# A change to a kernel

A Trainium2 kernel in raw Bass. Each change is traced through the code before it is run; then its result is given, and at the end why.

## The inputs

The reference program's inputs, by name, type and shape:

~~~text
x: float32 [8, 512, 256]
ctx_1024: float32 [8, 512, 256]
mask_BxS2_ff0: float32 [8, 512]
mask_Bx1xS_if1: int32 [8, 1, 512]
g_xattn: float32 [2]
g_ffn: float32 [2]
L0_xattn_Wq: float32 [256, 256]
L0_xattn_bq: float32 [256]
L0_xattn_Wk: float32 [256, 256]
L0_xattn_bk: float32 [256]
L0_xattn_Wv: float32 [256, 256]
L0_xattn_bv: float32 [256]
L0_xattn_Wp: float32 [256, 256]
L0_xattn_bp: float32 [256]
L0_ffn_gate_weight: float32 [32, 256]
L0_ffn_gate_up_proj: float32 [32, 384, 256]
L0_ffn_down_proj: float32 [32, 256, 192]
L1_xattn_Wq: float32 [256, 256]
L1_xattn_bq: float32 [256]
L1_xattn_Wk: float32 [256, 256]
L1_xattn_bk: float32 [256]
L1_xattn_Wv: float32 [256, 256]
L1_xattn_bv: float32 [256]
L1_xattn_Wo: float32 [256, 256]
L1_xattn_bo: float32 [256]
L1_ffn_wg: float32 [256, 8]
L1_ffn_w1: float32 [8, 256, 1024]
L1_ffn_b1: float32 [8, 1024]
L1_ffn_w2: float32 [8, 1024, 256]
L1_ffn_b2: float32 [8, 256]
~~~

## The kernel

This version passes the check below. Parts that the changes do not touch are left out, as marked.

~~~python
from contextlib import ExitStack
import concourse.bass as bass
from concourse import mybir
from concourse.alu_op_type import AluOpType as ALU
F32 = mybir.dt.float32
BF16 = mybir.dt.bfloat16
U32 = mybir.dt.uint32
I32 = mybir.dt.int32
ACT = mybir.ActivationFunctionType
AX = mybir.AxisListType
P = 128
B, S, D = 8, 512, 256
T = B * S
HEADS, DH = 16, 16
NT = S // P
NC = D // P
GROUPS = HEADS // 4
# ... lines 18 to 23 stand in the diff
STACK = DH * len(Q_TERM)
E0, CAP0, F0, K0 = 32, 256, 192, 8
E1, CAP1, F1, K1 = 8, 1024, 1024, 2
W0 = D + E0
W1 = D + 1 + E1
SLOTS = E0 * CAP0
SPARE = CAP1
# ... lines 31 to 34 left out
        self.nc, self.ctx = nc, ctx
def sb(c, ctx, name, shape, dt=F32):
    return ctx.enter_context(c.nc.sbuf_tensor(name, shape, dt))
# ... lines 38 to 48 left out
def count(per, half, par, extra=0):
    return half * (2 * per) + (per * par + extra)
def wait(eng, sem, value):
    if isinstance(value, int) and value <= 0:
        return
    eng.wait_ge(sem, value)
# ... lines 55 to 58 left out
def pipeline(eng, n_items, prologue, iteration):
    prologue((0, 0))
    iteration((0, 0), (0, 1))
    with eng.Fori(1, n_items // 2) as it:
        iteration((it - 1, 1), (it, 0))
        iteration((it, 0), (it, 1))
    iteration((n_items // 2 - 1, 1), None)
def constants(c, g_xattn, g_ffn, table, rows1, x1, x3):
    nc, ctx = c.nc, c.ctx
    c.ident = sb(c, ctx, "ident", [P, P])
# ... lines 69 to 76 stand in the diff
    c.key0 = sb(c, ctx, "key0", [P, E0])
    c.key1 = sb(c, ctx, "key1", [P, 2, E1])
    c.eid = sb(c, ctx, "eid", [P, E1])
    c.slot_in = sb(c, ctx, "slot_in", [P, E1, CAP1 // P])
    c.slot_at = sb(c, ctx, "slot_at", [P, E1, CAP1 // P])
    c.empty0 = ctx.enter_context(nc.semaphore("empty0"))
    c.lanes = sb(c, ctx, "lanes", [P, P], BF16)
    c.tok1 = sb(c, ctx, "tok1", [P, 1])
    c.spare1 = sb(c, ctx, "spare1", [P, SLOTS // P])
# ... lines 86 to 88 left out
    c.tile_no = sb(c, ctx, "tile_no", [P, NT * (SLOTS // P)])
    with ExitStack() as tmp:
        ii = sb(c, tmp, "ii", [P, 1024], I32)
        empty = sb(c, tmp, "empty", [P, SPARE // P, W1])
        sem = lambda n: tmp.enter_context(nc.semaphore(n))
        gate_in, tables, empty_set, empty_out, iota_s, made = (
            sem(n) for n in ("gate_in", "tables", "empty_set", "empty_out", "iota_s", "made"))
# ... lines 96 to 108 left out
        def _(dve):
# ... lines 110 to 112 left out
            dve.tensor_copy(empty[:, :, D:D + 1], ii[:, 200:200 + SPARE // P].unsqueeze(2)).then_inc(empty_set, 1)
# ... lines 114 to 128 left out
        def _(pool):
            pool.iota(ii[:, 200:200 + SPARE // P], pattern=[[P, SPARE // P]], base=T, channel_multiplier=1).then_inc(iota_s, 1)
            pool.iota(ii[:, 1:1 + NT], pattern=[[P, NT]], base=0, channel_multiplier=1)
            pool.iota(ii[:, 8:8 + E0], pattern=[[-CAP0, E0]], base=int(NOWHERE0), channel_multiplier=0)
            pool.iota(ii[:, 40:56].rearrange("p (k e) -> p k e", k=2), pattern=[[-SLOTS, 2], [-CAP1, E1]],
                      base=int(NOWHERE1), channel_multiplier=0)
            pool.iota(ii[:, 256:256 + P], pattern=[[1, P]], base=0, channel_multiplier=0)
            pool.iota(ii[:, 512:512 + NT * (SLOTS // P)].rearrange("p (t h) -> p t h", t=NT), pattern=[[P, NT], [0, SLOTS // P]],
                      base=0, channel_multiplier=0)
            pool.iota(ii[:, 384:385], pattern=[[1, 1]], base=1, channel_multiplier=1)
            pool.iota(ii[:, 400:400 + SLOTS // P].rearrange("p (e s) -> p e s", e=E0), pattern=[[0, E0], [P, CAP0 // P]],
                      base=T + 1, channel_multiplier=1)
            pool.iota(ii[:, 56:64], pattern=[[1, E1]], base=0, channel_multiplier=0)
            n = CAP1 // P
            pool.iota(ii[:, 64:64 + E1 * n].rearrange("p (e s) -> p e s", e=E1),
                      pattern=[[0, E1], [P, n]], base=0, channel_multiplier=1)
            pool.iota(ii[:, 128:128 + E1 * n].rearrange("p (e s) -> p e s", e=E1),
                      pattern=[[CAP1, E1], [P, n]], base=0, channel_multiplier=1).then_inc(iota_s, 1)
# ... lines 147 to 164 stand in the diff
TRIPS = {
    0: ("c", 2, 0, 0, 0), 1: ("c", 2, 1, 0, 1),
    18: ("list", -2, 0, 0, 0), 20: ("list", -2, 0, 1, 0), 22: ("list", -2, 0, 2, 0), 24: ("list", -2, 0, 3, 0), 3: ("k", 2, 0, 0, 0), 4: ("k", 2, 0, 1, 0), 5: ("shift", 0, 1, 0, 1),
    8: ("o", -1, 3, 0, 1), 9: ("k", 2, 1, 0, 0), 11: ("n", -1, 0, 0, 1), 12: ("k", 2, 1, 1, 0), 13: ("n", -1, 1, 0, 1),
    15: ("p", -1, 0, 0, 0), 16: ("p", -1, 0, 1, 0), 19: ("p", -1, 1, 0, 1), 21: ("p", -1, 1, 1, 1),
    26: ("o", 0, 0, 0, 0), 27: ("x", 3, 0, 0, 1), 28: ("x", 3, 1, 0, 0), 32: ("v", 2, 0, 0, 1), 35: ("v", 2, 0, 1, 1),
    36: ("shift", 1, 0, 0, 0), 39: ("o", 0, 1, 0, 0), 40: ("y", -1, 0, 0, 1), 41: ("y", -1, 1, 0, 0),
# ... lines 172 to 176 left out
STEPS = 64
N_HI = SLOTS // P
def attention(c, layer, x_in, ctx_in, mask, wq, bq, wk, bk, wv, bv, wp, bp, wroute, x_out, rows,
              qk_dram, mask_dram, tot0=None, token=None):
    nc = c.nc
    causal = layer == 0
    E = E0 if layer == 0 else E1
    CAP = CAP0 if layer == 0 else CAP1
    W = W0 if layer == 0 else W1
    NSEL = 1 if layer == 0 else 2
    NK = K0 if layer == 0 else K1
    NSCAT = NT * NK
# ... lines 189 to 191 left out
    ROW_SHIFT = STACK + 3 if causal else STACK
    ROWS = ROW_SHIFT + 3
    HALF = HEADS // 2
    with ExitStack() as ctx:
        t_ = lambda name, shape, dt=F32: sb(c, ctx, f"{name}_{layer}", shape, dt)
# ... lines 197 to 210 left out
        qk = t_("qk", [P, 2, NC, S])
        parts = t_("parts", [P, 2, 3, NC, S], BF16)
        qst = [t_(f"qst{i}", [ROWS, HEADS, S], BF16) for i in range(2)]
        kst = [t_(f"kst{i}", [ROWS, HEADS, S], BF16) for i in range(2)]
        va = [t_(f"va{i}", [P, NT, HEADS, 32]) for i in range(3)]
        pt = t_("pt", [P, 8, S])
# ... lines 217 to 219 left out
        nmx = t_("nmx", [P, NT, HEADS])
        m3 = [t_(f"m3_{i}", [P, NT, 3, HALF], BF16) for i in range(2)]
        m3T = [t_(f"m3T{i}", [3 * HALF, S], BF16) for i in range(2)]
# ... lines 223 to 226 left out
        N_ROW = 2 if layer else 1
# ... lines 228 to 231 left out
        i8 = t_("i8", [P, NT, 8], U32)
        i8f = t_("i8f", [P, NT, 8])
        sel = t_("sel", [P, NSEL, NT, E], BF16)
        selsum = t_("selsum", [P, NT, E])
        pos, okay = t_("pos", [P, NSEL, NT, E]), t_("okay", [P, NSEL, NT, E])
        base = t_("base", [P, NSEL, E])
        idx = [t_(f"idx{i}", [P, NT, 8], U32) for i in range(2)]
# ... lines 239 to 248 stand in the diff
            mask3 = t_("mask3", [3, B * S], BF16)
            maskc = t_("maskc", [P, B * NT])
        bank_ = lambda n: ctx.enter_context(nc.psum_tensor(f"{n}_{layer}", [P, 512], F32))
        work = [bank_(f"work{i}") for i in range(N_BANK)]
        mxb = [bank_(f"mxb{i}") for i in range(N_MX)]
        stb = [bank_(f"stb{i}") for i in range(N_ST)]
        ob = bank_("ob")
        with ExitStack() as tmp:
# ... lines 257 to 260 left out
            bv3 = pt[:, 7, 0:NC * 3].rearrange("p (c r) -> p c r", c=NC)
            b_f = [pt[0:3, 6, 0:D], pt[0:3, 6, D:2 * D]]
            b_h = [parts[0:3, 1, r, 0, 0:D] for r in range(3)]
            if layer == 0:
                route_nat = pt[0:E0, 0, 0:D]
# ... lines 266 to 276 left out
            def _(sp):
# ... lines 278 to 294 left out
                for i in range(2):
                    sp.dma_start(kst[i][ROW_SHIFT:ROW_SHIFT + 3, :, :], ones).then_inc(w_ones, 16)
                    if causal:
                        sp.dma_start(qst[i][ROW_MASK:ROW_MASK + 3, :, :], ones).then_inc(w_ones, 16)
# ... lines 299 to 302 left out
                sp.wait_ge(w_ones, 64 if causal else 32)
            @block.tensor
            def _(pe):
# ... lines 306 to 310 left out
                else:
# ... lines 312 to 318 left out
                    pe.transpose(stb[0][:, 0:B * NT], mcol, c.ident[0:B * NT, 0:B * NT]).then_inc(w_t, 1)
# ... lines 320 to 324 left out
            def _(dve):
# ... lines 326 to 332 left out
                dve.tensor_copy(bv3, bv_s[:, :].unsqueeze(2).to_broadcast([P, NC, 3])).then_inc(bv_rdy, 1)
                if layer == 0:
                    dve.tensor_scalar(mrow, mrow, 1.0 / SCALE, None, ALU.mult).then_inc(m_rdy, 1)
                    for r in range(3):
                        dve.wait_ge(m_rdy, 1 + 2 * r)
                        dve.tensor_copy(mparts[:, r, :], mrow).then_inc(m_rdy, 1)
                        if r < 2:
                            dve.wait_ge(m_rdy, 2 + 2 * r)
                            dve.tensor_tensor(mrow, mrow, mparts[:, r, :], ALU.subtract).then_inc(m_rdy, 1)
                    dve.wait_ge(w_in, n_w)
                    dve.tensor_scalar(wp_s[:, :, :], wp_s[:, :, :], c.gates[:, 0:1], None, ALU.mult).then_inc(bv_rdy, 1)
                    dve.wait_ge(w_t, 1)
                    dve.tensor_copy(wr_s[:, :, :], work[0][:, 0:NC * E0].rearrange("p (c e) -> p c e", c=NC)).then_inc(w_put, 1)
                else:
# ... lines 347 to 352 left out
                    dve.tensor_scalar(wp_s[:, :, :], mxb[1][:, :].rearrange("p (c n) -> p c n", c=NC),
                                      c.gates[:, 1:2], None, ALU.mult).then_inc(bv_rdy, 1)
                    dve.wait_ge(w_t, 5)
                    dve.tensor_copy(maskc[:, :], stb[0][:, 0:B * NT]).then_inc(w_put, 1)
# ... lines 357 to 361 left out
                def three(dst, src):
                    for r in range(3):
                        chain(dve.tensor_copy(b_h[r], src))
                        if r < 2:
                            chain(dve.tensor_tensor(src, src, b_h[r], ALU.subtract))
                    chain(dve.tensor_scalar(dst[:, :], b_h[0], c.ident[0:3, 0:1], None, ALU.mult))
                    for r in (1, 2):
                        chain(dve.scalar_tensor_tensor(out=dst[:, :], in0=b_h[r], scalar=c.ident[0:3, r:r + 1],
                                                       in1=dst[:, :], op0=ALU.mult, op1=ALU.add))
                if layer:
                    three(bq3, b_f[1])
                chain(dve.tensor_scalar(b_f[0], b_f[0], c.gates[0:3, layer:layer + 1], None, ALU.mult))
                dve.wait_ge(bv_out, 1)
                chain(dve.tensor_tensor(b_f[0], b_f[0], ob[0:3, 0:D], ALU.add))
                three(bp3, b_f[0])
        names = ("x_in", "c_in", "res_in", "parts_out", "x_out", "scat0", "scat1", "shift_in0", "shift_in1",
                 "max_full", "max_free", "st_full", "st_free", "pt_free", "ob_evac",
# ... lines 379 to 385 stand in the diff
        stack_in = [[sem(f"stack_in{i}_{g}") for g in range(GROUPS)] for i in range(2)]
        N_STACK = 16 * (13 if causal else 12)
        block = ctx.enter_context(nc.Block())
        ITERATIONS = range(-3, B + 2)
        def item(it, k):
# ... lines 391 to 400 stand in the diff
            return kt * P if causal else 0
        def k_to(qt):
            return (qt + 1) * P if causal else S
        @block.sync
        def _(sp):
            def load_x(n):
                wait(sp, s["xn_rdy"], n)
# ... lines 408 to 415 left out
            def parts_store(n):
                sp.wait_ge(s["lo_q"], n + 1)
                sp.wait_ge(s["lo_k"], n + 1)
                for g in range(GROUPS):
                    wait(sp, stack_in[n % 2][g], N_STACK * (n // 2))
                sp.dma_start(qk_dram[n % 2].rearrange("i r (c p) s -> p (i r c) s", p=P),
                             parts[:, :, :, :, :].rearrange("p i r c s -> p (i r c) s")).then_inc(s["parts_out"], 16)
            def stack(n, g):
                par = n % 2
                sp.wait_ge(s["parts_out"], 16 * (n + 1))
                wait(sp, s["st_full"], STEPS * (n - 2) + 16 * g + 16)
                for side, dst, terms in ((0, qst, Q_TERM), (1, kst, K_TERM)):
                    for r, term in enumerate(terms):
                        sp.dma_start(dst[par][DH * r:DH * r + DH, 4 * g:4 * g + 4, :],
                                     qk_dram[par][side, term].rearrange("(h d) s -> d h s", d=DH)[:, 4 * g:4 * g + 4, :]).then_inc(stack_in[par][g], 16)
                if causal:
                    sp.dma_start(kst[par][ROW_MASK:ROW_MASK + 3, 4 * g:4 * g + 4, :],
                                 mask_dram[:, n:n + 1, :].to_broadcast([3, 4, S])).then_inc(stack_in[par][g], 16)
# ... lines 434 to 448 left out
            for it in ITERATIONS:
                prev, cur, nxt, nn, n3 = (item(it, k) for k in range(-1, 4))
# ... lines 451 to 476 left out
            sp.wait_ge(s["x_out"], 16 * B)
            if layer == 0:
                sp.wait_ge(s["row_out"], 16 * B)
                sp.wait_ge(c.empty0, 16 * len(c.spares))
        @block.tensor
        def _(pe):
# ... lines 483 to 489 left out
            def trip(kind, b, t, part):
# ... lines 491 to 493 left out
                if kind == "x" or kind == "c":
# ... lines 495 to 499 left out
                    src = xn if kind == "x" else crow
                    for i in range(NT):
                        done = pe.transpose(out[:, i * P:(i + 1) * P], src[:, i, t * P:(t + 1) * P], c.ident[:, :])
                elif kind == "q":
                    if t == 0 and part == 0:
                        pe.wait_ge(evac["x"], 2 * b + 2)
                    done = pe.matmul(out[:, :], wq_s[:, part, t * P:(t + 1) * P], xT[:, part, :],
                                     start=part == 0, stop=part == 1 and not layer)
                    if layer and part == 1:
                        done = pe.matmul(out[:, :], bq3[:, t * P:(t + 1) * P], mask3[:, b * S:(b + 1) * S], start=False, stop=True)
                elif kind == "k":
                    if t == 0 and part == 0:
                        pe.wait_ge(evac["c"], 2 * b + 2)
                    done = pe.matmul(out[:, :], wk_s[:, part, t * P:(t + 1) * P], cT[:, part, :], start=part == 0, stop=part == 1)
                elif kind == "v":
                    tt = 2 * t + part
                    for ci in range(NC):
                        done = pe.matmul(out[:, part * D:(part + 1) * D], cT[:, ci, tt * P:(tt + 1) * P], wv_s[:, ci, :],
                                         start=ci == 0, stop=ci == NC - 1)
                elif kind == "o":
                    pe.wait_ge(s["ob_evac"], 4 * b + t + 1)
                    for i in range(NT):
                        done = pe.transpose(out[:, i * P:(i + 1) * P], oT[t % 2][:, i * P:(i + 1) * P], c.ident[:, :])
                elif kind == "n":
                    if t == 0:
                        pe.wait_ge(evac["o"], 4 * b + 4)
                    for i in range(NT):
                        done = pe.transpose(out[:, i * P:(i + 1) * P], on[:, i, t * P:(t + 1) * P], c.ident[:, :])
                elif kind == "p":
# ... lines 529 to 534 left out
                    done = pe.matmul(out[:, part * D:(part + 1) * D], c.onesb[0:3, :], bp3[:, :], start=False, stop=True)
                elif kind == "y":
                    if t == 0:
                        pe.wait_ge(s["row_rdy"], b + 1)
                    for i in range(NT):
                        done = pe.transpose(out[:, i * P:(i + 1) * P], rowb[b % N_ROW][:, i, t * P:(t + 1) * P], c.ident[:, :])
                elif kind == "lg":
                    pe.wait_ge(evac["y"], 2 * b + 2)
                    for i in range(NT):
                        for ci in range(NC):
                            done = pe.matmul(out[:, i * E:(i + 1) * E], yT[:, ci, i * P:(i + 1) * P], wr_s[:, ci, :],
                                             start=ci == 0, stop=ci == NC - 1)
                elif kind == "rank":
                    pe.wait_ge(s["sel_rdy"], b + 1)
                    for k in range(NSEL):
                        for i in range(NT + 1):
                            o = (k * (NT + 1) + i) * E
                            if i < NT:
                                done = pe.matmul(out[:, o:o + E], c.before[:, :], sel[:, k, i, :], start=True, stop=i == 0)
                            for ii in range(i):
                                done = pe.matmul(out[:, o:o + E], c.onesb[:, :], sel[:, k, ii, :],
                                                 start=i == NT and ii == 0, stop=ii == i - 1)
                elif kind == "list":
                    pe.wait_ge(s["lo_rdy"], 4 * b + part + 1)
                    for k in range(8):
                        done = pe.matmul(out[:, N_HI * part:N_HI * (part + 1)], lo1[part % 2][:, k, :], hv[part % 2][:, k, :],
                                         start=k == 0, stop=k == 7)
                else:
                    pe.wait_ge(s["mrdy"], 2 * b + t + 1)
                    for qt in range(NT):
                        done = pe.matmul(out[0:3 * HALF, qt * P:(qt + 1) * P],
                                         m3[t][:, qt, :, :].rearrange("p r h -> p (r h)"), c.identb[:, :], start=True, stop=True)
                if part == 1 or kind not in TWO_PARTS:
                    done.then_inc(full[kind], 1)
            def maxima(n, u):
                par, h, qt = n % 2, u // NT, u % NT
                rows_used = STACK + 3 if causal else STACK
                if u % 16 == 0:
                    pe.wait_ge(stack_in[par][u // 16], N_STACK * (n // 2 + 1))
# ... lines 574 to 584 stand in the diff
                    pe.wait_ge(s[f"shift_in{u // 32}"], 48 * (b + 1))
# ... lines 586 to 600 stand in the diff
                for j in range(4):
                    last = pe.matmul(ob[32 * j:32 * j + 32, q0:S], va[b % 3][:, kt, 4 * g + j, :],
                                     pt[:, 4 * (kt % 2) + j, q0:S], start=kt == 0, stop=kt == NT - 1,
                                     tile_position=(0, 32 * j))
                last.then_inc(s["pt_free"], 1)
            for it in ITERATIONS:
                prev, cur, nxt = (item(it, k) for k in range(-1, 2))
                for u in range(STEPS):
# ... lines 609 to 612 left out
                    if u == 2 and prev is not None:
                        values(prev, 3, 3)
# ... lines 615 to 621 left out
        def _(act):
            def exps(b, u):
                kt = u % 16 // 4
                if u % 4 == 0:
                    wait(act, s["pt_free"], 16 * b + u // 4 - 1)
                act.wait_ge(s["st_full"], STEPS * b + u + 1)
                act.activation(pt[:, u % 8, q_from(kt):S], stb[(STEPS * b + u) % N_ST][:, q_from(kt):S], ACT.Exp, scale=SCALE).then_inc(s["st_free"], 1)
# ... lines 629 to 632 left out
            def evacuate(kind, b, t):
                src = bank_of(kind, t)
                act.wait_ge(full[kind], 2 * b + t + 1)
                if kind == "x":
                    wait(act, full["q"], 2 * b)
                    act.activation(xT[:, t, :], src[:, :], ACT.Copy).then_inc(evac["x"], 1)
                elif kind == "c":
                    wait(act, full["v"], 2 * b)
                    act.activation(cT[:, t, :], src[:, :], ACT.Copy).then_inc(evac["c"], 1)
                elif kind == "n":
                    wait(act, full["p"], 2 * b)
                    act.activation(onT[:, t, :], src[:, :], ACT.Copy).then_inc(evac["n"], 1)
                elif kind == "y":
                    wait(act, full["lg"], b)
                    act.activation(yT[:, t, :], src[:, :], ACT.Copy).then_inc(evac["y"], 1)
                elif kind == "v":
                    if t == 0 and b > 2:
                        act.wait_ge(s["pt_free"], 16 * (b - 2))
                    act.activation(va[b % 3][:, 2 * t:2 * t + 2, :, 0:DH],
                                   src[:, :].rearrange("p (t h d) -> p t h d", t=2, h=HEADS), ACT.Copy).then_inc(evac["v"], 1)
                else:
                    side = 0 if kind == "q" else 1
                    if t == 0:
                        wait(act, s["parts_out"], 16 * b)
                    if layer and side == 0:
                        hi = act.activation(parts[:, 0, 0, t, :], src[:, :], ACT.Copy)
                        done = act.activation(qk[:, 0, t, :], src[:, :], ACT.Copy)
                    else:
                        bias = (bq_s, bk_s)[side][:, t:t + 1]
                        hi = act.activation(parts[:, side, 0, t, :], src[:, :], ACT.Identity, bias=bias)
                        done = act.activation(qk[:, side, t, :], src[:, :], ACT.Identity, bias=bias)
                    if t == 1:
                        hi.then_inc(s["hi_" + kind], 1)
                    done.then_inc(evac[kind], 1)
# ... lines 667 to 673 left out
            def norm2_apply(b, i):
                if i == 0:
                    act.wait_ge(s["rstd2_rdy"], b + 1)
                    if layer:
                        wait(act, s[f"scat{b % 2}"], 16 * NSCAT * (b // 2))
                    else:
                        wait(act, s["row_out"], 16 * b)
                last = act.activation(rowb[b % N_ROW][:, i, 0:D], xres[:, i, :], ACT.Identity, bias=shift2[:, i:i + 1],
                                      scale=rstdb[:, i:i + 1])
# ... lines 683 to 687 left out
            for it in ITERATIONS:
                prev, cur, n3 = item(it, -1), item(it, 0), item(it, 3)
# ... lines 690 to 708 left out
        def _(dve):
# ... lines 710 to 713 left out
            def norm1_mean(n):
# ... lines 715 to 717 left out
                last.then_inc(s["nchain"], 1)
                dve.wait_ge(s["nchain"], (NT + 1) * (n + 1))
                dve.tensor_scalar(minus1[:, :], mv[:, :, 0], -1.0, None, ALU.mult).then_inc(s["stat_rdy"], 1)
            def middle(n, side):
                dve.wait_ge(s[("rest_q", "rest_k")[side]], n + 1)
                wait(dve, s["parts_out"], 16 * n)
                dve.tensor_copy(parts[:, side, 1, :, :], qk[:, side, :, :]).then_inc(s[("mid_q", "mid_k")[side]], 1)
# ... lines 725 to 732 stand in the diff
                if r == 0:
                    dve.wait_ge(s["max_free"], STEPS * n + 32 * hf + 32)
                    wait(dve, full["shift"], 2 * n + hf - 1)
                else:
                    dve.wait_ge(link, at)
                cast = dve.tensor_copy(m3[hf][:, :, r, :], nmx[:, :, heads])
                if r == 2:
                    cast.then_inc(s["mrdy"], 1)
                else:
                    cast.then_inc(link, 1)
                    dve.wait_ge(link, at + 1)
                    dve.tensor_tensor(nmx[:, :, heads], nmx[:, :, heads], m3[hf][:, :, r, :], ALU.subtract).then_inc(link, 1)
# ... lines 745 to 748 left out
            def normalise(b, g):
                src = bank_of("o", g)[:, :].rearrange("p (t j c) -> p t j c", t=NT, j=4)
                dve.wait_ge(full["o"], 4 * b + g + 1)
                dve.reciprocal(rec4[:, :, :], src[:, :, :, DH]).then_inc(s["ochain"], 1)
# ... lines 753 to 755 left out
                dve.tensor_tensor(on[:, :, 4 * DH * g:4 * DH * (g + 1)].rearrange("p t (j d) -> p t j d", j=4), src[:, :, :, 0:DH],
                                  rec4[:, :, :].unsqueeze(3).to_broadcast([P, NT, 4, DH]), ALU.mult).then_inc(evac["o"], 1)
            def add_residual(b, t):
# ... lines 759 to 761 left out
                dve.tensor_tensor(xres[:, 2 * t:2 * t + 2, :], bank_of("p", t)[:, :].rearrange("p (t d) -> p t d", t=2),
                                  xres[:, 2 * t:2 * t + 2, :], ALU.add).then_inc(evac["p"], 1)
# ... lines 764 to 766 left out
            def norm2_mean(b):
# ... lines 768 to 772 left out
                dve.tensor_scalar(minus2[:, :], mvb[:, :, 0], -1.0, None, ALU.mult).then_inc(s["stat2_rdy"], 1)
            bc = lambda ap: ap.unsqueeze(2).to_broadcast([P, NT, E])
            def route(b, link):
                lg = bank_of("lg", 0)[:, 0:NT * E].rearrange("p (t e) -> p t e", t=NT)
                got = bank_of("rank", 0)[:, 0:NSEL * (NT + 1) * E].rearrange("p (k t e) -> p k t e", k=NSEL, t=NT + 1)
# ... lines 778 to 782 left out
                elif link == 1:
                    dve.tensor_tensor(lgs[:, :, :], lg, bc(lmx[:, :]), ALU.subtract).then_inc(s["lg_rdy"], 1)
# ... lines 785 to 820 left out
                elif link == 8:
                    if layer:
                        dve.tensor_scalar(rowb[b % N_ROW][:, :, D:D + 1], c.tok0[:, :].unsqueeze(2), float(S * b), None, ALU.add)
                    dve.tensor_tensor(rowb[b % N_ROW][:, :, W - E:W], ex[:, :, :], bc(rec[:, :]), ALU.mult).then_inc(s["gate_rdy"], 1)
# ... lines 825 to 831 left out
                elif link == 10:
                    dve.tensor_tensor(base[:, :, :], got[:, :, NT, :], base[:, :, :], ALU.add).then_inc(evac["rank"], 1)
# ... lines 834 to 840 left out
                elif link == 13:
                    last = dve.tensor_tensor(pos[:, :, :, :], pos[:, :, :, :], sel[:, :, :, :], ALU.mult)
                elif link == 14:
# ... lines 844 to 846 left out
                    else:
                        for k in range(2):
                            last = dve.tensor_reduce(k8[:, :, k], pos[:, k, :, :], AX.X, ALU.max)
                elif link == 15 and layer:
                    wait(dve, s[f"scat{b % 2}"], 16 * NSCAT * (b // 2))
                    dve.tensor_scalar(idx[b % 2][:, :, 0:NK], k8[:, :, 0:NK], -1.0, NOWHERE, ALU.mult, ALU.add).then_inc(s["idx_rdy"], 1)
                    dve.sem_inc(s["rchain"], 1)
                    return
                elif link == 15:
                    last = dve.tensor_scalar(idx[0][:, :, :], k8[:, :, :], -1.0, NOWHERE, ALU.mult, ALU.add)
                elif link == 16:
# ... lines 858 to 883 stand in the diff
                wait(dve, s["lchain"], b)
                if b:
                    dve.tensor_scalar(part_[:, :, :], got, 0.0, float(S * b), ALU.is_gt, ALU.mult)
                dve.tensor_tensor(listed[:, :, :], got, listed[:, :, :], ALU.add).then_inc(evac["list"], 1)
                dve.wait_ge(evac["list"], b + 1)
                if b:
                    dve.tensor_tensor(listed[:, :, :], listed[:, :, :], part_[:, :, :], ALU.add).then_inc(s["lchain"], 1)
                else:
                    dve.sem_inc(s["lchain"], 1)
            for it in ITERATIONS:
                done, prev, cur, nxt, nn, n3 = (item(it, k) for k in range(-2, 4))
                for u in range(STEPS):
# ... lines 896 to 903 stand in the diff
                        shift_part(cur, 1, u)
                    if u == 3 and nn is not None:
                        middle(nn, 0)
                    if u == 6 and cur is not None:
                        shift_out(cur, 1)
                    if u == 8 and prev is not None:
                        normalise(prev, 3)
                    if u in (9, 10, 11, 12) and n3 is not None:
                        norm1_stats(n3, u - 9)
                    if u == 13 and n3 is not None:
                        norm1_mean(n3)
                    if u in (17, 22) and prev is not None:
                        add_residual(prev, (17, 22).index(u))
                    if u == 21 and nn is not None:
                        middle(nn, 1)
                    if u in (23, 24, 26, 27) and prev is not None:
                        norm2_stats(prev, (23, 24, 26, 27).index(u))
# ... lines 921 to 943 left out
            if token is not None:
                dve.wait_ge(s["lchain"], B)
                dve.scalar_tensor_tensor(out=part_[:, :, :], in0=listed[:, :, :], scalar=0.0, in1=c.tile_no[:, :].rearrange("p (t h) -> p t h", t=NT),
                                         op0=ALU.is_gt, op1=ALU.mult).then_inc(s["lchain"], 1)
                dve.wait_ge(s["lchain"], B + 1)
                dve.tensor_tensor(listed[:, :, :], listed[:, :, :], part_[:, :, :], ALU.add).then_inc(s["lchain"], 1)
                dve.wait_ge(s["lchain"], B + 2)
                dve.tensor_reduce(found[:, :], listed[:, :, :].rearrange("p t h -> p h t"), AX.X, ALU.add).then_inc(s["lchain"], 1)
                dve.wait_ge(s["lchain"], B + 3)
                dve.scalar_tensor_tensor(out=missing[:, :], in0=found[:, :], scalar=0.0, in1=c.spare1[:, :],
                                         op0=ALU.is_equal, op1=ALU.mult).then_inc(s["lchain"], 1)
                dve.wait_ge(s["lchain"], B + 4)
                dve.scalar_tensor_tensor(out=token[:, :], in0=found[:, :], scalar=-1.0, in1=missing[:, :],
                                         op0=ALU.add, op1=ALU.add).then_inc(s["lchain"], 1)
            if tot0 is not None:
                dve.wait_ge(evac["rank"], B)
                dve.tensor_copy(tot0[:, :], base[:, 0, :]).then_inc(s["ochain"], 1)
        @block.gpsimd
        def _(pool):
            def norm1(n):
                pool.wait_ge(s["stat_rdy"], n + 1)
                wait(pool, s["xn_rdy"], n)
                at = (2 + layer) * n
                pool.tensor_scalar(rstd[:, :], mv[:, :, 1], EPS, None, ALU.add).then_inc(s["pchain"], 1)
                pool.wait_ge(s["pchain"], at + 1)
                pool.tensor_tensor(rstd[:, :], rstd[:, :], c.mhalf[:, :], ALU.pow).then_inc(s["pchain"], 1)
                pool.wait_ge(s["pchain"], at + 2)
                if layer:
                    pool.tensor_tensor(rstd[:, :], rstd[:, :], maskc[:, n * NT:(n + 1) * NT], ALU.mult).then_inc(s["pchain"], 1)
                    pool.wait_ge(s["pchain"], at + 3)
                pool.tensor_tensor(shift1[:, :], minus1[:, :], rstd[:, :], ALU.mult).then_inc(s["rstd_rdy"], 1)
# ... lines 975 to 986 stand in the diff
                pool.wait_ge(s["pchain2"], 2 * b + 1)
                pool.tensor_tensor(rstdb[:, :], rstdb[:, :], c.mhalf[:, :], ALU.pow).then_inc(s["pchain2"], 1)
                pool.wait_ge(s["pchain2"], 2 * b + 2)
                pool.tensor_tensor(shift2[:, :], minus2[:, :], rstdb[:, :], ALU.mult).then_inc(s["rstd2_rdy"], 1)
            def scatter(b, n0, n1):
                pool.wait_ge(s["idx_rdy"], b + 1)
                for n in range(n0, n1):
# ... lines 994 to 1032 stand in the diff
def experts0(c, table, gate_up, down, x, token):
    nc = c.nc
    FR = F0 - P
    assert 2 * FR == P
    TILES = CAP0 // P
    N_ROW, AHEAD = 6, 4
    with ExitStack() as ctx:
        t_ = lambda name, shape, dt=F32: sb(c, ctx, f"e0_{name}", shape, dt)
# ... lines 1041 to 1048 left out
        row = some(N_ROW, "row", [P, TILES, W0])
# ... lines 1050 to 1069 left out
        def _(pe):
            def turn(e):
# ... lines 1072 to 1080 left out
                for cc in range(NC):
                    wait(pe, s[("gu0_evac", "gu1_evac")[cc]], e)
# ... lines 1083 to 1137 left out
        def _(dve):
# ... lines 1139 to 1144 left out
            def hidden(e):
# ... lines 1146 to 1149 left out
                dve.tensor_tensor(h[e % 2][0:FR, 1, :], g_b[0:FR, CAP0:2 * CAP0], sg[0:FR, 1, :], ALU.mult).then_inc(s["h_done"], 1)
# ... lines 1151 to 1166 left out
        def _(pool):
# ... lines 1168 to 1174 left out
            def add(e):
# ... lines 1176 to 1178 left out
                for i in range(TILES):
                    pool.indirect_dma_start(x, bass.IndirectOffsetOnAxis(token[:, TILES * e + i:TILES * e + i + 1], 0), y[e % 3][:, i, :], None,
                                            bounds_check=T + SPARE - 1, oob_is_err=True, compute_op=ALU.add).then_inc(added[e % 2], 16)
# ... lines 1182 to 1189 left out
def experts1(c, rows, w1, b1, w2, b2, x, tot0, out):
    nc = c.nc
    TILES, HC = CAP1 // P, F1 // P
    HALF = CAP1 // 2
    with ExitStack() as ctx:
        t_ = lambda name, shape, dt=F32: sb(c, ctx, f"e1_{name}", shape, dt)
# ... lines 1196 to 1201 left out
        row = two("row", [P, TILES, W1])
# ... lines 1203 to 1240 left out
        def _(pe):
            def turn(n, k):
                par, cc, hf = n[1], k // 2, k % 2
# ... lines 1244 to 1288 left out
        def _(act):
            def evac(n, k):
                par, cc, hf = n[1], k // 2, k % 2
                act.wait_ge(s["x_full"], at(4, n, k + 1))
                act.activation(xT[par][:, cc, hf * HALF:(hf + 1) * HALF], xb[:, :], ACT.Copy).then_inc(s["x_evac"], 1)
# ... lines 1294 to 1313 left out
        def _(dve):
            full = tot0[:, :].unsqueeze(2).to_broadcast([P, E1, TILES])
            dve.tensor_tensor(late[:, :, :], c.slot_in[:, :, :], full, ALU.is_ge).then_inc(s["ichain"], 1)
            dve.tensor_scalar(gfl[:, :, :], full, -1.0, float(SLOTS), ALU.mult, ALU.add).then_inc(s["ichain"], 1)
            dve.wait_ge(s["ichain"], 2)
            dve.tensor_tensor(gfl[:, :, :], gfl[:, :, :], late[:, :, :], ALU.mult).then_inc(s["ichain"], 1)
            dve.wait_ge(s["ichain"], 3)
            dve.tensor_tensor(gidx[:, :, :], gfl[:, :, :], c.slot_at[:, :, :], ALU.add).then_inc(s["ichain"], 1)
            dve.wait_ge(s["ichain"], 4)
            def pick(n, first=False):
# ... lines 1324 to 1327 left out
                dve.tensor_copy(gidx_e[par][:, :].unsqueeze(1), gidx[:, bass.ds(e, 1), :]).then_inc(s["picked"], 1)
                if first:
                    dve.wait_ge(s["bias_in"], 32)
                dve.tensor_copy(b1_e[par][:, :].unsqueeze(1), b1_s[:, bass.ds(e, 1), :]).then_inc(s["small"], 1)
            def gates(n):
# ... lines 1333 to 1337 left out
                dve.tensor_scalar(wcol[par][:, :].unsqueeze(2), row[par][:, :, bass.ds(e + (D + 1), 1)],
                                  c.gates[:, 3:4], None, ALU.mult).then_inc(s["picked"], 1)
            def hidden(b, blk, ks):
# ... lines 1341 to 1343 left out
                for k in ks:
                    q = 8 * blk + k
                    dve.wait_ge(s["h_full"], at(16, b, q + 1))
                    dve.tensor_scalar(h[blk][:, k, :], hb[q % 4][:, :], b1_e[par][:, k:k + 1], 0.0, ALU.add, ALU.max).then_inc(s["dve_h"], 1)
            def result(b, blk):
# ... lines 1349 to 1352 left out
                for t in range(2):
# ... lines 1354 to 1356 left out
                    dve.tensor_tensor(ys, yb[t][:, :].rearrange("p (t d) -> p t d", t=2),
                                      b2_s[:, bass.ds(e, 1), :].to_broadcast([P, 2, D]), ALU.add).then_inc(s["y_evac"], 1)
                    dve.wait_ge(s["y_evac"], at(4, b, trip + 1))
                    for i in (2 * trip, 2 * trip + 1):
                        dve.tensor_scalar(y[par][:, i, :], y[par][:, i, :], wcol[par][:, i:i + 1], None, ALU.mult).then_inc(s["y_done"], 1)
# ... lines 1362 to 1376 left out
        def _(pool):
# ... lines 1378 to 1385 left out
            def add(b):
# ... lines 1387 to 1437 left out
~~~

## The check

Each version is built for the chip and then run in the instruction-level simulator with its race detector on. The run must end, and the outputs must be finite and agree with the reference within bounds. A version can fail by a data race, a semaphore race, a deadlock, NaN or inf, wrong values, a read of memory that it has not written, or a refusal by the build. The simulator fills memory that was never written with NaN and refuses most reads of bytes that still belong to an earlier tile. The race detector takes semaphore waits and drains, with what follows from them, as order. Queue order serves between TensorE's matmuls and transposes, except in the row-tile case below; on another engine it does not order a compute instruction's write after an earlier compute instruction's read, whatever the distance. It also counts as data races, when nothing orders them, two engines on one PSUM bank and 32-partition quadrant, reads included; two matmuls from different row tiles of one tiling mode into one bank and quadrant; and two Pool instructions in which different Q7 cores both read or both write the same 16 partitions, the cores being counted from each operand's start partition. A wait on an engine's compute instruction covers its earlier compute instructions. Most reads of SBUF or PSUM bytes last written under another tensor's name are refused, padding included.

## Change 1, to the kernel above

~~~diff
--- before.py
+++ after.py
@@ -18,6 +18,7 @@
 PAIRS = GROUPS // 2
 EPS = 1e-5
 SCALE = DH ** -0.5
+LARGEST = 3.0e38
 HIDDEN = -float(2 ** 100)
 Q_TERM = (0, 0, 1, 1, 0, 2)
 K_TERM = (0, 1, 0, 1, 2, 0)
@@ -69,8 +70,7 @@
     c.identb = sb(c, ctx, "identb", [P, P], BF16)
     c.before = sb(c, ctx, "before", [P, P], BF16)
     c.onesb = sb(c, ctx, "onesb", [P, P], BF16)
-    c.hide_st = sb(c, ctx, "hide_st", [P, P], BF16)
-    c.hide_max = sb(c, ctx, "hide_max", [P, P], BF16)
+    c.hide = sb(c, ctx, "hide", [P, S], BF16)
     c.gates = sb(c, ctx, "gates", [P, 4])
     c.mhalf = sb(c, ctx, "mhalf", [P, NT])
     c.tok0 = sb(c, ctx, "tok0", [P, NT])
@@ -147,18 +147,15 @@
             pool.memset(c.ident[:, :], 0.0)
             pool.memset(c.identb[:, :], 0.0)
             pool.memset(c.before[:, :], 1.0)
-            pool.memset(c.hide_st[:, :], 0.0)
-            pool.memset(c.hide_max[:, :], 0.0).then_inc(tables, 1)
+            pool.memset(c.hide[:, :], 0.0).then_inc(tables, 1)
             pool.wait_ge(tables, 1)
             for m in (c.ident, c.identb):
                 pool.affine_select(out=m[:, :], in_=m[:, :], compare_op=ALU.not_equal, fill=1.0,
                                    base=0, pattern=[[-1, P]], channel_multiplier=1)
             pool.affine_select(out=c.before[:, :], in_=c.before[:, :], compare_op=ALU.is_gt, fill=0.0,
                                base=0, pattern=[[1, P]], channel_multiplier=-1)
-            pool.affine_select(out=c.hide_st[:, :], in_=c.hide_st[:, :], compare_op=ALU.is_ge, fill=HIDDEN,
-                               base=0, pattern=[[1, P]], channel_multiplier=-1)
-            pool.affine_select(out=c.hide_max[:, :], in_=c.hide_max[:, :], compare_op=ALU.is_ge, fill=HIDDEN,
-                               base=0, pattern=[[-1, P]], channel_multiplier=1).then_inc(tables, 1)
+            pool.affine_select(out=c.hide[:, :], in_=c.hide[:, :], compare_op=ALU.is_ge, fill=HIDDEN,
+                               base=S - P, pattern=[[-1, S]], channel_multiplier=1).then_inc(tables, 1)
             pool.wait_ge(tables, 2)
 N_BANK = 2
 N_MX, N_ST = 2, 3
@@ -239,10 +236,9 @@
         if layer == 0:
             lo_u, hi_u = t_("lo_u", [P, NT, 8], U32), t_("hi_u", [P, NT, 8], U32)
             lo_f, hi_f = t_("lo_f", [P, NT, 8]), t_("hi_f", [P, NT, 8])
-            lo_d = [t_(f"lo_d{i}", [P, 8, P], BF16) for i in range(2)]
-            hi_d = [t_(f"hi_d{i}", [P, 8, N_HI], BF16) for i in range(2)]
             lo1 = [t_(f"lo1_{i}", [P, 8, P], BF16) for i in range(2)]
             hv = [t_(f"hv{i}", [P, 8, N_HI], BF16) for i in range(2)]
+            masked = [t_(f"masked{i}", [P, S], BF16) for i in range(4)]
             listed, part_ = t_("listed", [P, NT, N_HI]), t_("part_", [P, NT, N_HI])
             found, missing = t_("found", [P, N_HI]), t_("missing", [P, N_HI])
         if layer:
@@ -379,7 +375,7 @@
                  "nchain", "stat_rdy", "pchain", "rstd_rdy", "xn_rdy", "hi_q", "hi_k", "rest_q", "rest_k", "mid_q", "mid_k",
                  "lo_q", "lo_k", "mchain0", "mchain1", "ochain", "nchain2", "stat2_rdy", "pchain2", "rstd2_rdy", "row_rdy",
                  "rchain", "lg_rdy", "ex_rdy", "sel_rdy", "idx_rdy", "mrdy", "gate_rdy", "row_out",
-                 "apart_rdy", "lo_rdy", "hchain", "lchain")
+                 "pt_rdy", "lo_rdy", "lchain")
         s = {n: sem(n) for n in names}
         full = {kind: sem(f"{kind}_full") for kind in PER_ITEM}
         evac = {kind: sem(f"{kind}_evac") for kind in PER_ITEM}
@@ -391,10 +387,6 @@
             return it + k if 0 <= it + k < B else None
         def bank_of(kind, t):
             return work[BANK[kind, t]]
-        def on_dve(b, t):
-            return b == B - 1 and t % 2 == 1
-        def apart(b, t):
-            return 4 * b + t + 1 if b < B - 1 else 4 * b + t // 2 + 1
         def rows_of(b):
             return slice(b * S, (b + 1) * S)
         def q_from(kt):
@@ -574,11 +566,8 @@
                 wait(pe, s["max_free"], STEPS * n + u - N_MX + 1)
                 nk = k_to(qt)
                 out = mxb[(STEPS * n + u) % N_MX]
-                last = pe.matmul(out[:, 0:nk], qst[par][0:rows_used, h, qt * P:(qt + 1) * P],
-                                 kst[par][0:rows_used, h, 0:nk], start=True, stop=not causal)
-                if causal:
-                    last = pe.matmul(out[:, nk - P:nk], c.identb[:, :], c.hide_max[:, :], start=False, stop=True)
-                last.then_inc(s["max_full"], 1)
+                pe.matmul(out[:, 0:nk], qst[par][0:rows_used, h, qt * P:(qt + 1) * P],
+                          kst[par][0:rows_used, h, 0:nk], start=True, stop=True).then_inc(s["max_full"], 1)
             def scores(b, u):
                 par, g, kt, j = b % 2, u // 16, u % 16 // 4, u % 4
                 if u % 32 == 0:
@@ -586,15 +575,15 @@
                 wait(pe, s["st_free"], STEPS * b + u - N_ST + 1)
                 q0, h = q_from(kt), 4 * g + j
                 out = stb[(STEPS * b + u) % N_ST]
-                last = pe.matmul(out[:, q0:S], kst[par][0:ROWS, h, kt * P:(kt + 1) * P],
-                                 qst[par][0:ROWS, h, q0:S], start=True, stop=not causal)
-                if causal:
-                    last = pe.matmul(out[:, q0:q0 + P], c.identb[:, :], c.hide_st[:, :], start=False, stop=True)
-                last.then_inc(s["st_full"], 1)
+                pe.matmul(out[:, q0:S], kst[par][0:ROWS, h, kt * P:(kt + 1) * P],
+                          qst[par][0:ROWS, h, q0:S], start=True, stop=True).then_inc(s["st_full"], 1)
             def values(b, g, kt):
                 if g == 0 and kt == 0:
                     pe.wait_ge(evac["v"], 2 * b + 2)
-                pe.wait_ge(s["st_free"], STEPS * b + 16 * g + 4 * kt + 4)
+                if causal:
+                    pe.wait_ge(s["pt_rdy"], 16 * b + 4 * g + kt + 1)
+                else:
+                    pe.wait_ge(s["st_free"], STEPS * b + 16 * g + 4 * kt + 4)
                 if kt == 0:
                     wait(pe, s["ob_evac"], 4 * b + g)
                 q0 = q_from(kt)
@@ -725,8 +714,14 @@
             def maxima(n, u):
                 h, qt = u // NT, u % NT
                 dve.wait_ge(s["max_full"], STEPS * n + u + 1)
-                dve.tensor_reduce(nmx[:, qt, h:h + 1], mxb[(STEPS * n + u) % N_MX][:, 0:k_to(qt)], AX.X, ALU.max,
-                                  negate=True).then_inc(s["max_free"], 1)
+                got = mxb[(STEPS * n + u) % N_MX][:, 0:k_to(qt)]
+                if causal:
+                    wait(dve, s["max_free"], STEPS * n + u - 3)
+                    dve.tensor_tensor_reduce(out=masked[u % 4][:, 0:k_to(qt)], in0=got, in1=c.hide[:, S - k_to(qt):S], scale=-1.0,
+                                             scalar=LARGEST, op0=ALU.add, op1=ALU.min,
+                                             accum_out=nmx[:, qt, h:h + 1]).then_inc(s["max_free"], 1)
+                else:
+                    dve.tensor_reduce(nmx[:, qt, h:h + 1], got, AX.X, ALU.max, negate=True).then_inc(s["max_free"], 1)
             def shift_part(n, hf, r):
                 heads = slice(HALF * hf, HALF * hf + HALF)
                 link, at = s[f"mchain{hf}"], 4 * n + 2 * r
@@ -858,26 +853,20 @@
                     dve.tensor_scalar(lo_u[:, :, :], idx[0][:, :, :], P - 1, None, ALU.bitwise_and)
                     last = dve.tensor_scalar(hi_u[:, :, :], idx[0][:, :, :], 7, None, ALU.logical_shift_right)
                 else:
-                    wait(dve, s["apart_rdy"], 4 * b)
                     dve.tensor_copy(lo_f[:, :, :], lo_u[:, :, :])
                     dve.tensor_copy(hi_f[:, :, :], hi_u[:, :, :]).then_inc(s["idx_rdy"], 1)
                     dve.sem_inc(s["rchain"], 1)
                     return
                 last.then_inc(s["rchain"], 1)
             def one_hot(b, t):
+                dve.wait_ge(s["idx_rdy"], b + 1)
                 wait(dve, full["list"], 4 * b + t - 1)
-                if on_dve(b, t):
-                    dve.tensor_tensor(lo1[t % 2][:, :, :], c.lanes[:, :].unsqueeze(1).to_broadcast([P, 8, P]),
-                                      lo_f[:, t, :].unsqueeze(2).to_broadcast([P, 8, P]), ALU.is_equal)
-                    dve.tensor_tensor(hv[t % 2][:, :, :], c.lanes[:, 0:N_HI].unsqueeze(1).to_broadcast([P, 8, N_HI]),
-                                      hi_f[:, t, :].unsqueeze(2).to_broadcast([P, 8, N_HI]), ALU.is_equal).then_inc(s["hchain"], 1)
-                    dve.wait_ge(s["hchain"], t // 2 + 1)
-                    dve.tensor_scalar(hv[t % 2][:, :, :], hv[t % 2][:, :, :], c.tok1[:, 0:1], None, ALU.mult).then_inc(s["lo_rdy"], 1)
-                else:
-                    dve.wait_ge(s["apart_rdy"], apart(b, t))
-                    dve.tensor_scalar(lo1[t % 2][:, :, :], lo_d[t % 2][:, :, :], 0.0, None, ALU.is_equal)
-                    dve.tensor_scalar(hv[t % 2][:, :, :], hi_d[t % 2][:, :, :], 0.0, c.tok1[:, 0:1],
-                                      ALU.is_equal, ALU.mult).then_inc(s["lo_rdy"], 1)
+                for k in range(8):
+                    dve.tensor_scalar(lo1[t % 2][:, k, :], c.lanes[:, :], lo_f[:, t, k:k + 1], None, ALU.is_equal)
+                for k in range(8):
+                    last = dve.tensor_scalar(hv[t % 2][:, k, :], c.lanes[:, 0:N_HI], hi_f[:, t, k:k + 1], c.tok1[:, 0:1],
+                                             ALU.is_equal, ALU.mult)
+                last.then_inc(s["lo_rdy"], 1)
             def enlist(b):
                 got = bank_of("list", 0)[:, 0:NT * N_HI].rearrange("p (t h) -> p t h", t=NT)
                 dve.wait_ge(full["list"], 4 * b + 4)
@@ -896,8 +885,8 @@
                     if nxt is not None:
                         maxima(nxt, u)
                     if layer == 0 and done is not None:
-                        if u in (8, 14, 19, 23):
-                            one_hot(done, (8, 14, 19, 23).index(u))
+                        if u in (6, 13, 19, 21):
+                            one_hot(done, (6, 13, 19, 21).index(u))
                         if u == 25:
                             enlist(done)
                     if u < 3 and cur is not None:
@@ -975,12 +964,19 @@
             def rest(n, side):
                 pool.wait_ge(evac[("q", "k")[side]], 2 * n + 2)
                 pool.wait_ge(s[("hi_q", "hi_k")[side]], n + 1)
-                src = qk[:, side, :, :]
-                pool.tensor_tensor(src, src, parts[:, side, 0, :, :], ALU.subtract).then_inc(s[("rest_q", "rest_k")[side]], 1)
+                for cc in range(NC):
+                    last = pool.tensor_tensor(qk[:, side, cc, :], qk[:, side, cc, :], parts[:, side, 0, cc, :], ALU.subtract)
+                last.then_inc(s[("rest_q", "rest_k")[side]], 1)
             def low(n, side):
                 pool.wait_ge(s[("mid_q", "mid_k")[side]], n + 1)
-                pool.tensor_tensor(parts[:, side, 2, :, :], qk[:, side, :, :], parts[:, side, 1, :, :],
-                                   ALU.subtract).then_inc(s[("lo_q", "lo_k")[side]], 1)
+                for cc in range(NC):
+                    last = pool.tensor_tensor(parts[:, side, 2, cc, :], qk[:, side, cc, :], parts[:, side, 1, cc, :], ALU.subtract)
+                last.then_inc(s[("lo_q", "lo_k")[side]], 1)
+            def hide(b, g, kt):
+                pool.wait_ge(s["st_free"], STEPS * b + 16 * g + 4 * kt + 4)
+                seen = pt[:, 4 * (kt % 2):4 * (kt % 2) + 4, kt * P:(kt + 1) * P]
+                pool.affine_select(out=seen, in_=seen, compare_op=ALU.is_ge, fill=0.0, base=0, pattern=[[0, 4], [1, P]],
+                                   channel_multiplier=-1).then_inc(s["pt_rdy"], 1)
             def norm2(b):
                 pool.wait_ge(s["stat2_rdy"], b + 1)
                 pool.tensor_scalar(rstdb[:, :], mvb[:, :, 1], EPS, None, ALU.add).then_inc(s["pchain2"], 1)
@@ -994,39 +990,26 @@
                     i, k = n // NK, n % NK
                     pool.indirect_dma_start(rows, bass.IndirectOffsetOnAxis(idx[b % 2][:, i, k:k + 1], 0), rowb[b % N_ROW][:, i, :], None,
                                             bounds_check=2 * SLOTS - 1, oob_is_err=False).then_inc(s[f"scat{b % 2}"], 16)
-            def differ(b, t):
-                pool.wait_ge(s["idx_rdy"], b + 1)
-                wait(pool, s["lo_rdy"], 4 * b + t - 1)
-                pool.tensor_tensor(lo_d[t % 2][:, :, :], c.lanes[:, :].unsqueeze(1).to_broadcast([P, 8, P]),
-                                   lo_f[:, t, :].unsqueeze(2).to_broadcast([P, 8, P]), ALU.subtract)
-                pool.tensor_tensor(hi_d[t % 2][:, :, :], c.lanes[:, 0:N_HI].unsqueeze(1).to_broadcast([P, 8, N_HI]),
-                                   hi_f[:, t, :].unsqueeze(2).to_broadcast([P, 8, N_HI]), ALU.subtract).then_inc(s["apart_rdy"], 1)
-            def place(b, quarter):
-                if layer:
-                    scatter(b, NSCAT // 4 * quarter, NSCAT // 4 * (quarter + 1))
-                elif not on_dve(b, quarter):
-                    differ(b, quarter)
             for it in ITERATIONS:
-                done, prev, nn, n3 = item(it, -2), item(it, -1), item(it, 2), item(it, 3)
-                if done is not None:
-                    place(done, 0)
-                    place(done, 1)
-                if nn is not None:
-                    low(nn, 0)
-                if done is not None:
-                    place(done, 2)
-                if n3 is not None:
-                    norm1(n3)
-                if nn is not None:
-                    rest(nn, 1)
-                if done is not None:
-                    place(done, 3)
-                if nn is not None:
-                    low(nn, 1)
-                if prev is not None:
-                    norm2(prev)
-                if n3 is not None:
-                    rest(n3, 0)
+                done, prev, cur, nn, n3 = item(it, -2), item(it, -1), item(it, 0), item(it, 2), item(it, 3)
+                for u in range(STEPS):
+                    if layer and done is not None and u in (0, 16, 18, 24):
+                        quarter = (0, 16, 18, 24).index(u)
+                        scatter(done, NSCAT // 4 * quarter, NSCAT // 4 * (quarter + 1))
+                    if causal and cur is not None and u % 4 == 3:
+                        hide(cur, u // 16, u % 16 // 4)
+                    if u == 5 and nn is not None:
+                        low(nn, 0)
+                    if u == 14 and n3 is not None:
+                        norm1(n3)
+                    if u == 16 and nn is not None:
+                        rest(nn, 1)
+                    if u == 22 and nn is not None:
+                        low(nn, 1)
+                    if u == 29 and prev is not None:
+                        norm2(prev)
+                    if u == 61 and n3 is not None:
+                        rest(n3, 0)
             if layer:
                 for par in range(2):
                     pool.wait_ge(s[f"scat{par}"], 16 * NSCAT * (B // 2))
~~~

### Trace

1. Hunks in order.
- Constants: adds `LARGEST`; `hide_st` and `hide_max` become one `c.hide` [128, 512] bf16, built on Pool by memset and `affine_select`.
- Layer 0 tiles: `lo_d`, `hi_d` go; `masked` 4 x [128, 512] bf16 comes.
- Semaphores: `apart_rdy`, `hchain` go; `pt_rdy` comes. `on_dve`, `apart` go.
- PE `maxima` and `scores`: the mask matmuls into `mxb` and `stb` go. `values` waits on `pt_rdy` when causal.
- DVE `maxima`: `tensor_tensor_reduce` from `mxb` and `c.hide` into `masked[u % 4]` and `nmx`.
- DVE route loses its `apart_rdy` wait; `one_hot` writes `lo1`, `hv` directly, at steps 6, 13, 19, 21.
- Pool: `rest`, `low` split per `cc`; new `hide` on `pt`; `differ`, `place` go; the loop is laid out per step.

2. `c.hide`. The predicate is `S - P + p - j >= 0`, that is 384 + p - j; where false the fill is HIDDEN. DVE reads `c.hide[:, S - nk:S]`. For qt = 0, nk = 128, j = 384 + k, kept when k <= p. For qt = 3, nk = 512, j = k, kept when k <= 384 + p, the query index. The mask is causal on every tile. The select follows `pool.wait_ge(tables, 1)`, and every byte is written under the name `hide`.

3. Space. Removed per partition: `lo_d` 2 x 2048, `hi_d` 2 x 1024, two hide tiles 512, in all 6656 bytes. Added: `masked` 4096, `hide` 1024, in all 5120. Layer 0 shrinks; other phases grow by 512 bytes.

4. DVE `maxima`. One input is in PSUM, one in SBUF, which the Trainium skill page "PSUM — Partial Sum Buffer" allows. With `scale=-1.0`, `op1=ALU.min` and start 3.0e38, the accumulator is min of -(score + hide), the negated masked maximum. Hidden entries become about 1.27e30, finite in bf16. `nmx` is fp32. Rewrite of `masked[u % 4]`: `max_free >= 64n + u - 3` means step u - 4 has finished; at n = 0, u = 4 the value is 1, step 0. For u <= 3, n = 0 the value is at most 0 and is skipped on a first write. At n = 7, u = 63 it is 508, step 59 of that item, the same slot 3. That reuse is ordered. Whether the builder accepts a bf16 `out` beside an fp32 `accum_out`, the Trainium skill does not say.

5. `pt` and Pool `hide`. ACT step u writes `pt[:, u % 8, q_from(kt):S]`; with u = 16g + 4kt + j, the slot is 4(kt % 2) + j, matching `seen`. `hide` waits on `st_free >= 64b + 16g + 4kt + 4`, all four exps. `values` waits on `pt_rdy >= 16b + 4g + kt + 1`; Pool increments once per group in the same order, so b = 0, g = 0, kt = 0 needs 1 and b = 7, g = 3, kt = 3 needs 128. ACT rewrites a slot set after `pt_free >= 16b + u // 4 - 1`, the values matmul two groups back, which followed that group's `hide`. Operands start at partition 0 and lie in SBUF. The predicate `col - p >= 0` keeps query >= key. The chain closes.

6. Do Pool and PE block each other? Pool's `low(nn, 0)` at u = 5 needs DVE `middle(nn, 0)` at u = 3, which needs `rest(n3, 0)` from u = 61 of the previous iteration. `norm1` at u = 14 needs `norm1_mean` at DVE u = 13. `low(nn, 1)` at 22 needs `middle(nn, 1)` at DVE 21, which needs `rest(nn, 1)` at Pool 16; `hide` at 19 lies between and needs scores up to step 19. Each printed producer stands at an earlier step than its consumer, or at the same one. The PE placement of `values` (lines 609 to 612, 615 to 621) is left out, so no cycle is shown.

7. What does the exp now see on the diagonal block? Before, `c.hide_st` was added into `stb[:, q0:q0 + P]`, so future keys gave exp of a huge negative number, 0. Now ACT computes `Exp(SCALE * (score - max))` for future keys too, while the maximum from step 4 covers only allowed keys. The argument is no longer bounded by 0. For query 0 the maximum is its single own score. If key 0 carries the additive row from `mask_dram`, large and negative for a padded key, a later unpadded key gives a very large positive argument. Without padding, fp32 overflows once 0.25 x (future score - allowed maximum) exceeds about 88, a raw gap of 352. The three-term bf16 split of q and k and the separate maxima pass point to scores of wide range. An inf written to `pt` would be replaced by `fill=0.0` before the values matmul, but it would exist on the way. The input scale is not printed, so this fault is possible, not certain.

8. `one_hot` and the removed `wait(dve, s["apart_rdy"], 4 * b)`. That wait ordered the write `dve.tensor_copy(lo_f, lo_u)` of item b after Pool's reads for item b - 1. The reads of `lo_f`, `hi_f` are now on DVE, in `one_hot(b - 1, t)`, and queue order does not order a later write after them. What covers them? `one_hot(done, 3)` at u = 21 increments `lo_rdy` to 4b' + 4 (b' = done); PE "list" part 3 at step 24 waits on it; `enlist` at DVE u = 25 waits on `full["list"] >= 4b' + 4`. A wait on the last `hv` write covers the earlier DVE reads. The route links for `prev` follow the "y" trips at steps 40 and 41, hence after u = 25 on DVE; their exact placement (lines 921 to 943) is left out. The `enlist` wait closes it. The read after write is covered by `dve.wait_ge(s["idx_rdy"], b + 1)`.

9. Reuse of `lo1[t % 2]`, `hv[t % 2]`. The wait is `full["list"] >= 4b + t - 1`. At t = 2 (u = 19) it needs 4b + 1, part 0 at PE step 18; at t = 3 (u = 21) it needs 4b + 2, part 1 at step 20. Part 2 at step 22 needs `lo_rdy >= 4b + 3` from u = 19, part 3 at 24 needs u = 21. `enlist` waiting for 4b + 4 confirms four increments per item. No cycle. The pointer scalars `hi_f` and `c.tok1` are both fp32, the same dtype, as the Trainium skill page "VectorE: DVE Perf Modes" requires of two scalars.

10. Removed Pool waits. `differ` took its `idx_rdy` and `lo_rdy` waits along with its buffers. In layer 1 the four `scatter` quarters keep their order relative to `norm2(prev)` at u = 29; `low(nn, 0)` and `norm1` now precede quarter 1, and their producers at DVE u = 3 and 13 wait on no scatter in the printed lines. The split `rest` and `low` touch disjoint `cc` slices and signal on the last instruction.

11. Weighing. The waits on `masked`, `pt`, `lo_f` and `lo1` each close on a printed line, and no deadlock or space fault shows. The one guarantee removed is the bound on the exp argument for future keys in the diagonal block (step 7), which would be met in the first exps of item 0 on every schedule if the data span is wide enough. A build refusal of `tensor_tensor_reduce` would come earlier but has no printed support. The forecast is an inf in `pt`, with a pass as the close alternative.

Verdict before the run: it produces NaN or inf (chance of passing: 42 in 100).

### Result

The version passed the check. It also gave the right result on a Trainium2 chip.

## Why change 1 passed

A near version failed with a data race:

~~~text
RaceCondition: Single-core race (core 0)
WRITE(masked_0) without proper synchronization with prior op WRITE(masked_0) which is DVE instruction #60, but this WRITE is only synchronized with DVE instructions through #59.
Prior Instruction I-6859 : DVE TENSOR_TENSOR_REDUCE_ADD_MIN wait:S[max_full_0]>=1 out=[dt.bfloat16@masked_0_set:[[512, 128], [1, 128]], dt.float32@nmx_0_set:[[64, 128], [1, 1]]] in=[dt.float32@mxb0_0_set:[[512, 128], [1, 128]], dt.bfloat16@hide_set+384:[[512, 128], [1, 128]], 300000000000000000000000000000000000000, -1] isa_opcode=174 verify=True op_name=TENSOR_TENSOR_REDUCE_ADD_MIN rd1_en=True subdim=0 shape=CustomDveShape.TTSS imm2=0.0 row=1 perf_max=0 stateful=False 
[cut]
~~~

From that version to this one:

~~~diff
--- before.py
+++ after.py
@@ -239,5 +239,5 @@
             lo1 = [t_(f"lo1_{i}", [P, 8, P], BF16) for i in range(2)]
             hv = [t_(f"hv{i}", [P, 8, N_HI], BF16) for i in range(2)]
-            masked = t_("masked", [P, S], BF16)
+            masked = [t_(f"masked{i}", [P, S], BF16) for i in range(4)]
             listed, part_ = t_("listed", [P, NT, N_HI]), t_("part_", [P, NT, N_HI])
             found, missing = t_("found", [P, N_HI]), t_("missing", [P, N_HI])
@@ -717,5 +717,6 @@
                 got = mxb[(STEPS * n + u) % N_MX][:, 0:k_to(qt)]
                 if causal:
-                    dve.tensor_tensor_reduce(out=masked[:, 0:k_to(qt)], in0=got, in1=c.hide[:, S - k_to(qt):S], scale=-1.0,
+                    wait(dve, s["max_free"], STEPS * n + u - 3)
+                    dve.tensor_tensor_reduce(out=masked[u % 4][:, 0:k_to(qt)], in0=got, in1=c.hide[:, S - k_to(qt):S], scale=-1.0,
                                              scalar=LARGEST, op0=ALU.add, op1=ALU.min,
                                              accum_out=nmx[:, qt, h:h + 1]).then_inc(s["max_free"], 1)
~~~

The tightest new access is the scratch output of the causal DVE `maxima`: every `tensor_tensor_reduce` writes `masked` while accumulating into `nmx`. In the near version `masked` was one tile, and the only DVE wait before each write was on `max_full`. PE's own wait, `max_free >= STEPS * n + u - N_MX + 1` with `N_MX` = 2, makes step u follow step u - 2 only. Step u - 1 stays unordered. The message fits: DVE instruction #60, with `max_full_0>=1` and `hide_set+384` (u = 0, qt = 0), is followed by a write synchronized only through #59, likely u = 1.

The rule comes from the message: two writes to the same bytes on DVE need a wait or an explicit drain between them, and queue order does not count.

This version rotates `masked[u % 4]`, so neighbouring steps write different tiles, and `wait(dve, s["max_free"], STEPS * n + u - 3)` puts step u after step u - 4, the last writer of that slot. The PE chain through `max_full` likely covers that too; four tiles without the wait: not run. No printed line reads `masked`, so harm on a chip from the near version's race is not shown.

The unmasked exps of future keys on the diagonal block are zeroed by Pool `hide` before `values`, which waits on `pt_rdy`.

The trace in hindsight. Step 11 went wrong in the weight it gave step 7, whose reading of the code is true. Step 7 states that "`fill=0.0`" replaces any inf before the values matmul and that the fault is "possible, not certain"; step 11 still made it the forecast. It assumed unchecked that a future score exceeds the allowed maximum by about 352, or that key 0 is padded. Neither rests on a printed line, and "point to scores of wide range" was a guess. The printed code shows `hide` covering exactly columns `kt * P:(kt + 1) * P` of the four slots, and `values` waiting on `pt_rdy`, so nothing from future keys reaches `ob`. With every sync step closed, a pass followed. The unbounded exp argument is present in the passing version; wider inputs: not run.

Step 4 closed `masked` correctly but omitted the PE chain through `max_full`. Step 10's "now precede quarter 1" is right: before, quarter 1 came first.

To carry over. When a reduction gains a scratch `out` tile that is rewritten every step, check that a semaphore wait or an explicit drain orders each write after the last write to that slot, even on one engine. A fault that hangs on an unprinted input scale ranks below a pass whose waits all close.
